# A change to a kernel

A Trainium2 kernel in raw Bass. Each change is traced through the code before it is run; then its result is given, and at the end why.

## The inputs

From the reference program:

~~~python
kernel_name = 'mk_lm_tower_d1_tok_ids512_r4_312ec1'
~~~

The reference program's inputs, by name, type and shape:

~~~text
x: int32 [128, 128]
L0_tok_pos_table: float32 [512, 128]
L0_tok_nest_table: float32 [16, 128]
L0_tok_seg_table: float32 [8, 128]
L0_tok_W: float32 [384, 128]
L0_attn_wq: float32 [128, 8, 64]
L0_attn_bq: float32 [8, 64]
L0_attn_wk: float32 [128, 8, 64]
L0_attn_bk: float32 [8, 64]
L0_attn_wv: float32 [128, 8, 64]
L0_attn_bv: float32 [8, 64]
L0_attn_wo: float32 [8, 64, 128]
L0_attn_bo: float32 [128]
L0_ffn_router_w: float32 [8, 128]
L0_ffn_router_b: float32 [8]
L0_ffn_fc1_w: float32 [8, 512, 128]
L0_ffn_fc1_b: float32 [8, 512]
L0_ffn_fc2_w: float32 [8, 128, 256]
L0_ffn_fc2_b: float32 [8, 128]
~~~

## The kernel

This version passes the check below. Parts that the changes do not touch are left out, as marked.

~~~python
import numpy as np
import concourse.bass as bass
from concourse import mybir
from concourse.alu_op_type import AluOpType as ALU
from contextlib import ExitStack
S = 128
D = 128
HEADS, HD = 8, 64
PAIRS = HEADS // 2
NEST, SEG = 16, 8
PARTS = 3
CODES = PARTS * (NEST + SEG)
EXPERTS, HID = 8, 256
D2 = D + EXPERTS
FC1 = 2 * HID
GB = 4
OB = 2 * GB
BLK = 256
PART = D + 2
ROW = 2 * PART
TOKEN, BASE, TARGET = D + 1, PART, ROW - 1
WEIGHT = (ROW - 2, D)
GOES_TO = (TARGET, TOKEN)
W1ROW = 2 * FC1 + 4
TOPK = 2
HQ = S // 2
PACK = 2 * S + 2 * HQ
LISTS = TOPK * EXPERTS
XBUFS = 8
WBUFS = 4
NEG_INF = -10000000000.0
HUGE = 3.0e38
EPS = 1e-5
LEAD = 64
SW_LEAD = 16
PER_SEQUENCE = ("project", "probsT", "mix", "scale1")
def octet_steps(octets_done):
    steps = []
    def late(*step):
        if step[1] + octets_done * (OB if step[0] in PER_SEQUENCE else 2) >= 0:
            steps.append(step)
    for k in range(OB):
        half, n = k // GB, k % GB
        steps.append(("scores", k))
        steps.append(("query", half + 1, n))
        late("scale1", k - 1)
        steps.append(("max", k))
        steps.append(("key", half + 1, n))
        if octets_done == 0 and k == 0:
            steps.extend(("value", 0, n) for n in range(GB))
            steps.append(("onehot", 2))
        if n == 0:
            steps.append(("embed", half + 2))
        elif n == 1:
            steps.append(("embed_r", half + 2))
        elif n == 2:
            steps.append(("normT", half + 2))
        elif n == 3:
            late("route_ranks", half - 2)
        late("probsT", k - 1)
        late("project", k - 2)
        steps.append(("exp", k, 0))
        late("mix", k - 1)
        if n == 0:
            steps.append(("embed_add", half + 2))
            steps.append(("stats", half + 2))
            late("route_rows", half - 3)
        elif n == 1:
            steps.append(("norm", half + 2))
            late("route_top", half - 2)
        elif n == 2:
            steps.append(("xlo", half + 2))
            late("route_choose", half - 2)
            late("route_norm", half - 1)
        elif n == 3:
            steps.append(("onehot", half + 3))
            late("route_scale", half - 1)
            late("route_weight", half - 2)
        steps.append(("scale0", k))
        if n == 0:
            steps.append(("rstd", half + 2))
            late("scatter", half - 3, 0, GB)
        elif n == 1:
            late("scatter", half - 3, GB, TOPK * GB)
        elif n == 2:
            late("route_rstd", half - 1)
        elif n == 3:
            steps.append(("residual", half + 1))
        if octets_done == 0:
            steps.extend(("pad", n) for n in ((2 * k, 2 * k + 1) if k < GB else (GB + k,)))
            steps.append(("w1_hi", k))
        if octets_done == 1:
            steps.append(("w1_lo", k))
        steps.append(("exp", k, 1))
        steps.append(("value", half + 1, n))
    return steps
FINAL = (
    ((("route_rows", -3), ("route_top", -2), ("route_choose", -2)), (("scatter", -3, 0, 4),)),
# ... lines 99 to 106 left out
def final_steps():
    steps = []
    for k in range(OB):
        steps.append(("scores", k))
        if k < GB:
            steps.append(("query", 1, k))
        steps += [("scale1", k - 1), ("max", k)]
        if k < GB:
            steps.append(("key", 1, k))
        steps += [("probsT", k - 1), ("project", k - 2), ("exp", k, 0), ("mix", k - 1)]
        steps += [*FINAL[k][0], ("scale0", k), *FINAL[k][1], ("exp", k, 1)]
        if k < GB:
            steps.append(("value", 1, k))
    steps += [("scale1", OB - 1), ("route_rows", 0), ("scatter", 0, 0, 4)]
    steps += [("probsT", OB - 1), ("project", OB - 2), ("mix", OB - 1), ("project", OB - 1)]
    steps += [(w, 1) for w in ("route_norm", "route_rstd", "route_logits", "route_top", "route_choose", "route_ranks",
                               "route_apply", "route_weight", "route_rows")]
    return steps + [("scatter", 1, 0, 4), ("scatter", 0, 4, 8), ("scatter", 1, 4, 8)]
def first_steps():
    steps = [(w, 0) for w in ("onehot", "split", "embed", "embed_add", "embed_r", "vtable", "stats", "rstd")] + [("onehot", 1)]
    steps += [("norm", 0), ("normT", 0), ("embed", 1), ("embed_add", 1), ("embed_r", 1), ("xlo", 0), ("bias", 0)]
    behind = ((("stats", 1), ("rstd", 1)), (("norm", 1), ("normT", 1)), (("xlo", 1),), (("residual", 0),))
    for n in range(PAIRS):
        steps += [(w, 0, n) for w in ("query", "key")] + [*behind[n]]
    return steps + [("vsplit", 0)]
def build(nc, a, out, codes_dram, xs, spare, nseq):
    F32, F32R, BF16, I32 = mybir.dt.float32, mybir.dt.float32r, mybir.dt.bfloat16, mybir.dt.int32
    ACT = mybir.ActivationFunctionType
    AX = mybir.AxisListType.X
# ... lines 136 to 138 left out
    NT = nseq * S
    PH = NT // BLK + EXPERTS
    R = NT + BLK
    PR = EXPERTS * (R + BLK)
    TRASH = LISTS + EXPERTS
    ctx = ExitStack()
    with ctx:
        def sb(name, shape, dt=F32):
            return ctx.enter_context(nc.sbuf_tensor(name, shape, dt))
        def sem(name):
            return ctx.enter_context(nc.semaphore(name))
        led = []
        def led_sem(name):
            s = sem(name)
            led.append(s)
            return s
        ident = sb("ident", [128, 128])
        causal = sb("causal", [128, PACK]); triangle = sb("triangle", [128, HQ])
        part_code = sb("part_code", [CODES, 1])
        part_mask = sb("part_mask", [CODES, PARTS + 1])
        small = sb("small", [CODES, 4])
# ... lines 160 to 173 left out
        onehot = [sb(f"onehot{i}", [CODES, GB * S], BF16) for i in range(2)]
        h = [sb(f"h{i}", [S, GB, D2]) for i in range(2)]
        stats = sb("stats", [S, GB, 6]); moments = sb("moments", [S, GB, 2])
# ... lines 177 to 181 left out
        kT = [sb(f"kT{i}", [128, PAIRS, GB * S]) for i in range(2)]
        v = [sb(f"v{i}", [S, GB, HEADS * HD]) for i in range(2)]
        taken = [0, 0]
        def scratch(room, parts, cols, dt=F32):
            at = taken[room]
            n = cols // 2 if dt == BF16 else cols
            taken[room] += n
            t = v[room][0:parts].rearrange("p a b -> p (a b)")[:, at:at + n]
            return t if dt == F32 else t.bitcast(dt)
# ... lines 191 to 200 left out
        masked = [sb(f"masked{i}", [S, HEADS, S]) for i in range(2)]
        v_full_t = masked[1][0:CODES].rearrange("p n k -> p (n k)")[:, 0:HEADS * HD]
        v_rest, v_part = [masked[1][0:CODES].rearrange("p n k -> p (n k)")[:, HEADS * HD:].bitcast(BF16)[:, n * HEADS * HD:(n + 1) * HEADS * HD] for n in range(2)]
        neg_max = [sb(f"neg_max{i}", [S, 2, 4]) for i in range(2)]
        probs = [sb(f"probs{i}", [S, HEADS, S]) for i in range(2)]
        sums = [sb(f"sums{i}", [S, 2, 4]) for i in range(2)]
        inv_sums = [sb(f"inv_sums{i}", [S, 2, 6]) for i in range(2)]
        masked_p = [t[:].rearrange("p n k -> p (n k)")[:, 0:2 * PACK].rearrange("p (e c) -> p e c", e=2) for t in masked]
        probs_p = [t[:].rearrange("p n k -> p (n k)")[:, 0:2 * PACK].rearrange("p (e c) -> p e c", e=2) for t in probs]
        slots = (slice(0, S), slice(S, 2 * S), slice(2 * S, 2 * S + HQ), slice(2 * S + HQ, PACK))
        probsT = sb("probsT", [S, HEADS, S])
# ... lines 212 to 252 left out
        ps = ctx.enter_context(nc.psum_tensor("ps", [128, 8, 512], F32))
        SCORES, PROBST, MIX, QUERY, KEY, VALUE = 0, 2, 4, 5, 6, 7
# ... lines 255 to 259 left out
        moments_ready = led_sem("moments_ready"); normed_ready = led_sem("normed_ready"); normT_full = led_sem("normT_full")
        xhi_ready = led_sem("xhi_ready"); xlo_ready = led_sem("xlo_ready")
        qk_full = led_sem("qk_full"); qk_ready = led_sem("qk_ready"); v_full = led_sem("v_full"); v_ready = led_sem("v_ready")
        scores_full = led_sem("scores_full"); masked_ready = led_sem("masked_ready"); max_ready = led_sem("max_ready")
        probs_ready = led_sem("probs_ready"); pTa_full = led_sem("pTa_full"); pTb_full = led_sem("pTb_full")
        pTa_ready = led_sem("pTa_ready"); pTb_ready = led_sem("pTb_ready"); mix_full = led_sem("mix_full")
        mixT_ready = led_sem("mixT_ready")
# ... lines 267 to 298 left out
        def bank_of(kind, G, opening):
            if not opening:
                return VALUE
            return {"embed": (SCORES, PROBST), "embed_r": (SCORES + 1, PROBST + 1), "normT": (VALUE, MIX)}[kind][G]
        def carry_wait(eng):
            eng.sem_inc(wait_carried, 1)
        XB, H1, H2, YB = [0, 7], [1, 3], [2, 4], [5, 6]
        @block.sync
        def _(sp):
# ... lines 308 to 328 left out
            def load_codes(G, par):
                sp.wait_ge(onehot_ready, LEAD + G - 1)
                sp.dma_start(code_rows[par][0:PARTS * NEST], codes_dram[0:1, bass.ds(G * GB * S, GB * S)].broadcast_to([PARTS * NEST, GB * S])).then_inc(codes_in[par], 16)
                sp.dma_start(code_rows[par][PARTS * NEST:CODES], codes_dram[1:2, bass.ds(G * GB * S, GB * S)].broadcast_to([PARTS * SEG, GB * S])).then_inc(codes_in[par], 16)
            def pad_pair(n):
                sp.wait_ge(s_pads, n + 1)
                es = slice(2 * (n % 4), 2 * (n % 4) + 2)
                rows = pad_rows[:].rearrange("p n r c -> p n (r c)")
                if n < 2 * 4:
                    front = xs[n // 4][0:EXPERTS * R].rearrange("(e r) c -> e r c", e=EXPERTS)[es, 0:BLK]
                    sp.dma_start(front.rearrange("n (p r) c -> p n (r c)", r=2), rows).then_inc(s_trash, 16)
                    sp.wait_ge(s_trash, 16 * (n + 1))
                else:
                    for k in range(TOPK):
                        idle = xs[k][EXPERTS * R:PR].rearrange("(n p r) c -> p n (r c)", n=EXPERTS, r=2)
                        sp.dma_start(idle[:, es], rows).then_inc(s_trash, 16)
                    sp.wait_ge(s_trash, 16 * (2 * n - 6))
                sp.sem_inc(s_pads_out, 1)
            def octet(o, steps):
                for st in steps:
                    if st == ("scores", 0) and ("onehot", 3) in steps:
                        load_codes(2 * o + 3, 1)
                    if st == ("scores", 4) and ("onehot", 4) in steps:
                        load_codes(2 * o + 4, 0)
                    if st[0] == "pad":
                        pad_pair(st[1])
                    if st[0] == "route_norm":
                        G = 2 * o + st[1]
                        sp.wait_ge(h2_ready, LEAD + GB * (G + 1))
                        for k in range(TOPK):
                            sp.wait_ge(scattered[st[1] % 2][k], SW_LEAD + 16 * GB * (o + (st[1] - st[1] % 2) // 2))
                            carry_wait(sp)
                        sp.dma_start(normed2[st[1] % 2][:, :, BASE:BASE + D], h2[st[1] % 2][:, :, 0:D]).then_inc(h2_stored[st[1] % 2], 16)
            def load_rows(k, i, j):
                sp.wait_ge(added[j], SW_LEAD + 32 * i)
                carry_wait(sp)
                first = sp.value_load(table[0:1, bass.ds(XBUFS * i + j, 1)], min_val=0, max_val=PR - BLK)
                sp.dma_start(xt[j], xs[k][bass.ds(first, BLK)].rearrange("(p r) c -> p r c", r=2)).then_inc(xt_in[j], 16)
            def load_part(i, j, part):
                if part == 0:
                    sp.wait_ge(added[j], SW_LEAD + 32 * i)
                    carry_wait(sp)
                first = sp.value_load(table[0:1, XBUFS * i + j:XBUFS * i + j + 1], min_val=0, max_val=PR - BLK)
                cols = slice(part * PART, (part + 1) * PART)
                rows = xs[1][bass.ds(first, BLK)].rearrange("(p r) c -> p r c", r=2)
                sp.dma_start(xt[j][:, :, cols], rows[:, :, cols]).then_inc((xt_in, base_in)[part][j], 16)
# ... lines 375 to 407 left out
        def _(pool):
            own = [0]
            def link(ins):
                own[0] += 1
                ins.then_inc(p_own, 1)
                pool.wait_ge(p_own, own[0])
# ... lines 414 to 416 left out
            link(pool.affine_select(out=ident[:], in_=ident[:], compare_op=ALU.not_equal, fill=1.0, base=0,
                                    pattern=[[-1, 128]], channel_multiplier=1))
            pool.tensor_scalar(centre[:], ident[:], -1.0 / D, None, ALU.add).then_inc(s_centre, 1)
            link(pool.memset(bias_o[:, D:D2], 0.0))
            link(pool.memset(triangle[:], HUGE))
            link(pool.affine_select(out=triangle[:], in_=triangle[:], compare_op=ALU.is_ge, fill=NEG_INF, base=-HQ,
                                    pattern=[[-1, HQ]], channel_multiplier=1))
            link(pool.affine_select(out=triangle[:], in_=triangle[:], compare_op=ALU.is_ge, fill=HUGE, base=-HQ,
                                    pattern=[[0, HQ]], channel_multiplier=1))
            link(pool.affine_select(out=triangle[:], in_=triangle[:], compare_op=ALU.is_ge, fill=NEG_INF, base=0,
                                    pattern=[[-1, HQ]], channel_multiplier=1))
            for t in (*probs, masked[0]):
                link(pool.memset(t[:].rearrange("p n k -> p (n k)")[:, 2 * PACK:HEADS * S], 0.0))
            link(pool.memset(causal[:], HUGE))
            for n in (1, 3, 4, 5):
                link(pool.tensor_copy(causal[:, n * HQ:(n + 1) * HQ], triangle[:]))
            link(pool.memset(ones[:], 1.0))
# ... lines 434 to 454 left out
            def step(o, st, opening=False):
                kind, i = st[0], st[1]
                if kind == "rstd":
                    G = 2 * o + i
# ... lines 459 to 464 left out
                elif kind == "route_rstd":
                    G = 2 * o + i
# ... lines 467 to 472 left out
                elif kind in ("route_scale", "route_apply"):
                    G = 2 * o + i
# ... lines 475 to 499 left out
                elif kind == "residual":
                    G = 2 * o + i
# ... lines 502 to 521 left out
                elif kind == "route_ranks":
                    G = 2 * o + i
# ... lines 524 to 581 left out
        def _(act):
# ... lines 583 to 602 left out
            def halve(n, z):
                act.wait_ge(x3T_full, LEAD + n + 1)
                act.wait_ge(h2_full, LEAD + n - 1)
                nc.scalar.copy(x3_hi[z], ps[:, XB[z], 0:BLK]).then_inc(x3hi_ready, 1)
            def weights(n, j, e):
                act.wait_ge(actT_ready, LEAD + 2 * (n - WBUFS + 1))
                carry_wait(act)
                act.dma_start(w1_now[j % WBUFS][:].bitcast(F32), w1_parts[:, bass.ds(e, 1)].bitcast(F32).rearrange("p a c -> p (a c)")).then_inc(w1_in[j % WBUFS], 16)
                act.wait_ge(y_ready, LEAD + n - XBUFS + 1)
                nc.scalar.copy(b2_now[j][:], b2_all[:, bass.ds(e * D, D)]).then_inc(b2_ready, 1)
            def block_of(n, j, experts, last=False, ahead=True):
                z = j % 2
                act.wait_ge(h1_full, LEAD + n + 1)
                act.wait_ge(actT_ready, LEAD + 2 * (n - 1))
                for f in range(2):
                    nc.scalar.activation(gate[z][:, f], ps[:, H1[z], f * BLK:(f + 1) * BLK], ACT.Silu,
                                         bias=b1_now[j % WBUFS][:, f:f + 1]).then_inc(gate_ready, 1)
                if ahead:
                    weights(n + WBUFS - 1, (j + WBUFS - 1) % XBUFS, (experts >> (3 * j)) & (EXPERTS - 1))
                if not last:
                    halve(n + 2, z)
            def step(o, st, opening=False):
# ... lines 625 to 651 left out
                elif kind == "exp":
                    b, par, half = OB * o + i, i % 2, st[2]
                    if half == 0:
                        act.wait_ge(max_ready, LEAD + b + 1)
                        act.wait_ge(pTb_full, LEAD + b - 1)
                    for n in range(4):
                        ins = nc.scalar.activation(probs_p[par][:, half, slots[n]], masked_p[par][:, half, slots[n]], ACT.Exp,
                                                   bias=neg_max[par][:, half, n:n + 1], scale=1.0, accum_out=sums[par][:, half, n:n + 1])
                    ins.then_inc(probs_ready if half else exp0_ready, 1)
                elif kind == "probsT":
                    b, gp, j = OB * o + i, (i // GB) % 2, i % GB
# ... lines 663 to 666 left out
                    nc.scalar.activation(probsT[:, 0:4], ps[:, PROBST].rearrange("p (n k) -> p n k", n=4), ACT.Identity,
                                         scale=rstd_now[gp][:, j:j + 1]).then_inc(pTa_ready, 1)
                    act.wait_ge(pTb_full, LEAD + b + 1)
                    nc.scalar.activation(probsT[:, 4:8], ps[:, PROBST + 1].rearrange("p (n k) -> p n k", n=4), ACT.Identity,
                                         scale=rstd_now[gp][:, j:j + 1]).then_inc(pTb_ready, 1)
                elif kind == "route_ranks":
                    G = 2 * o + i
                    act.wait_ge(gap_ready, LEAD + G + 1)
                    act.wait_ge(weight1_ready, LEAD + G)
                    nc.scalar.activation(gap_exp[:], gap[:], ACT.Exp).then_inc(gap_exp_ready, 1)
                elif kind == "w1_hi":
                    act.wait_ge(s_w1, 16)
# ... lines 679 to 704 left out
            def experts_of(i):
                return act.value_load(table_p[0:1, bass.ds(i, 1)], min_val=0, max_val=EXPERTS ** XBUFS - 1)
# ... lines 707 to 719 left out
        def _(dve):
            own = [0]
            def link(ins):
                own[0] += 1
                ins.then_inc(s_dve, 1)
                dve.wait_ge(s_dve, own[0])
            V = nc.vector
# ... lines 727 to 777 left out
            def invert(par, e):
                V.reciprocal(inv_sums[par][:, e, 0:4].rearrange("p (a r) -> p a r", a=2), sums[par][:, e, 0:2].unsqueeze(2).broadcast_to([S, 2, 2]))
                return V.reciprocal(inv_sums[par][:, e, 4:6], sums[par][:, e, 2:4])
            def step(o, st, opening=False, final=False):
# ... lines 782 to 791 left out
                    V.tensor_tensor(h[par][:, :, 0:D], ps[:, bank_of("embed", G, opening)].rearrange("p (j d) -> p j d", j=GB),
                                    pos_emb[:, 0:D].unsqueeze(1).broadcast_to([S, GB, D]), ALU.add).then_inc(embedded, 1)
# ... lines 794 to 797 left out
                elif kind == "stats":
# ... lines 799 to 803 left out
                    dve.wait_ge(bn_done, LEAD + G + 1)
                    carry_wait(dve)
                    for j in range(GB):
                        ins = V.bn_aggr(moments[:, j], stats[:, j])
# ... lines 808 to 821 left out
                elif kind == "xlo":
                    dve.wait_ge(xhi_ready, LEAD + G + 1)
                    V.tensor_tensor(xT_lo[par][:], ps[:, bank_of("normT", G, opening)], xT_hi[par][:].bitcast(F32), ALU.subtract).then_inc(xlo_ready, 1)
                elif kind == "scores":
                    dve.wait_ge(scores_full, LEAD + b + 1)
                    dve.wait_ge(probs_ready, LEAD + b - 1)
                    V.tensor_tensor(masked_p[par], ps[:, SCORES:SCORES + 2, 0:PACK], causal[:].unsqueeze(1).broadcast_to([S, 2, PACK]),
                                    ALU.min).then_inc(masked_ready, 1)
                elif kind == "max":
                    dve.wait_ge(masked_ready, LEAD + b + 1)
                    V.tensor_reduce(neg_max[par][:, :, 0:2], masked_p[par][:, :, 0:2 * S].rearrange("p e (a k) -> p e a k", a=2), AX, ALU.max, negate=True)
                    V.tensor_reduce(neg_max[par][:, :, 2:4], masked_p[par][:, :, 2 * S:PACK].rearrange("p e (a k) -> p e a k", a=2), AX, ALU.max,
                                    negate=True).then_inc(max_ready, 1)
                elif kind == "value":
                    j = st[2]
                    dve.wait_ge(tab_copied, 5)
                    dve.wait_ge(v_full, LEAD + GB * G + j + 1)
                    dve.wait_ge(mix_full, LEAD + GB * (G - 2) + j + 1)
                    V.tensor_tensor(v[par][:, j], ps[:, VALUE], pos_v[:], ALU.add).then_inc(v_ready, 1)
                elif kind == "scale0":
                    dve.wait_ge(exp0_ready, LEAD + b + 1)
                    dve.wait_ge(scaled0, LEAD + (OB * o if final else b - 1))
                    invert(par, 0).then_inc(inv0_ready, 1)
                    if final:
# ... lines 846 to 849 left out
                elif kind == "scale1":
                    dve.wait_ge(probs_ready, LEAD + b + 1)
                    invert(par, 1).then_inc(inv1_ready, 1)
                    dve.wait_ge(inv1_ready, LEAD + b + 1)
# ... lines 854 to 933 left out
            def raw_logits(G, par):
                dve.wait_ge(rstd2_ready, LEAD + G + 1)
                V.tensor_tensor(raw[:], h2[par][:, :, D:D2], rstd2[:].unsqueeze(2).broadcast_to([S, GB, EXPERTS]), ALU.mult).then_inc(raw_ready, 1)
            def apply_norm(o, i, par):
                for k in range(TOPK):
                    dve.wait_ge(scattered[par][k], SW_LEAD + 16 * GB * (o + (i - par) // 2))
                for j in range(GB):
                    ins = V.tensor_scalar(normed2[par][:, j, 0:D], h2[par][:, j, 0:D], moments2[:, j, 0:1], rstd2[:, j:j + 1],
                                          ALU.subtract, ALU.mult)
                ins.then_inc(normed2_ready, 1)
            def add_bias(G):
                dve.wait_ge(raw_ready, LEAD + G + 1)
                dve.wait_ge(top_at_ready, LEAD + G)
                V.tensor_tensor(logits[:], raw[:],
                                bias_r[:].unsqueeze(1).broadcast_to([S, GB, EXPERTS]), ALU.add).then_inc(logits_ready, 1)
            def group_turn(o, i):
                return o + (0 if i >= 0 else -1)
            table_steps = [0]
            def link_table(ins):
                table_steps[0] += 1
                ins.then_inc(table_own, 1)
                dve.wait_ge(table_own, LEAD + table_steps[0])
            def count_blocks():
                dve.wait_ge(ends_ready, LEAD + 1)
                link_table(V.tensor_copy(ends_f[:, :, 0:EXPERTS], ends[:].rearrange("p (k e) -> p k e", k=TOPK)))
                link_table(V.tensor_tensor(tiles_f[:], ends_f[:, :, 0:EXPERTS], region[0:1], ALU.subtract))
                link_table(V.tensor_scalar(tiles_i[:], tiles_f[:], float(BLK - 1), None, ALU.add))
                link_table(V.tensor_scalar(tiles_i[:], tiles_i[:], 8, None, ALU.logical_shift_right))
                link_table(V.tensor_copy(tiles_9[:, :, 0:EXPERTS], tiles_i[:]))
                link_table(V.scalar_tensor_tensor(origin[:], tiles_9[:], float(-BLK), ends_f[:], ALU.mult, ALU.add))
                link_table(V.tensor_tensor(apart[:], origin[:, :, 1:EXPERTS + 1], ends_f[:, :, 0:EXPERTS], ALU.subtract))
# ... lines 965 to 980 left out
            def rest(n, z):
                dve.wait_ge(x3hi_ready, LEAD + n + 1)
                V.tensor_tensor(x3_lo[z], ps[:, XB[z], 0:BLK], x3_hi[z].bitcast(F32), ALU.subtract).then_inc(x3lo_ready, 1)
            def give(k, i, j):
                dve.wait_ge(fc2_full, LEAD + XBUFS * i + j + 1)
                dve.wait_ge(added[j], SW_LEAD + 32 * i)
                dve.wait_ge(based, LEAD + XBUFS * i + j + 1)
                for r in range(2):
                    ins = V.scalar_tensor_tensor(y[j][:, r, 0:D], ps[:, YB[j % 2], r * D:(r + 1) * D], xt[j][:, r, WEIGHT[k]:WEIGHT[k] + 1],
                                                 xt[j][:, r, BASE:BASE + D], ALU.mult, ALU.add)
                ins.then_inc(y_ready, 1)
            def base(k, i, j, apart=False):
                dve.wait_ge(xt_in[j], LEAD + 16 * (i + 1))
                if apart:
                    dve.wait_ge(base_in[j], LEAD + 16)
                dve.wait_ge(b2_ready, LEAD + XBUFS * i + j + 1)
                for r in range(2):
                    ins = V.scalar_tensor_tensor(xt[j][:, r, BASE:BASE + D], b2_now[j][:], xt[j][:, r, WEIGHT[k]:WEIGHT[k] + 1],
                                                 xt[j][:, r, BASE:BASE + D], ALU.mult, ALU.add)
                ins.then_inc(based, 1)
            def block_of(n, j):
                z = j % 2
                dve.wait_ge(h2_full, LEAD + n + 1)
                dve.wait_ge(fc2_full, LEAD + n - 1)
                for f in range(2):
                    dve.wait_ge(gate_ready, LEAD + 2 * n + f + 1)
                    V.scalar_tensor_tensor(actT[z][:, f], ps[:, H2[z], f * BLK:(f + 1) * BLK], b1_now[j % WBUFS][:, 2 + f:3 + f], gate[z][:, f],
                                           ALU.add, ALU.mult).then_inc(actT_ready, 1)
# ... lines 1009 to 1051 left out
        def _(pe):
            T = nc.tensor
# ... lines 1054 to 1083 left out
            def three(dst, w_hi_, w_lo_, x_hi_, x_lo_):
                T.matmul(dst, w_hi_, x_hi_, start=True, stop=False)
                T.matmul(dst, w_hi_, x_lo_, start=False, stop=False)
                return T.matmul(dst, w_lo_, x_hi_, start=False, stop=True)
            def turned(e, n):
                bank = ps[:, PROBST + e].rearrange("p (c a q) -> p a c q", c=2, a=2)
                return bank[:, n, :, HQ:S] if n < 2 else bank[0:HQ, n - 2, :, 0:HQ]
            def step(o, st, opening=False, final=False):
                kind, i = st[0], st[1]
                G, b, par = 2 * o + i, OB * o + i, i % 2
                if kind == "embed":
                    bank = bank_of(kind, G, opening)
                    if not opening:
                        pe.wait_ge(v_ready, LEAD + GB * (G - 1))
                    pe.wait_ge(onehot_ready, LEAD + G + 1)
                    for j in range(GB):
                        ins = T.matmul(ps[:, bank, j * D:(j + 1) * D], onehot[par][:, j * S:(j + 1) * S], code_table[:, 0:D],
                                       start=True, stop=True)
                    ins.then_inc(embed_full, 1)
                elif kind == "embed_r":
                    bank = bank_of(kind, G, opening)
                    if not opening:
                        pe.wait_ge(v_ready, LEAD + GB * (G - 1) + 1)
                    for j in range(GB):
                        ins = T.matmul(ps[:, bank, j * EXPERTS:(j + 1) * EXPERTS], onehot[par][:, j * S:(j + 1) * S], code_table[:, D:D2],
                                       start=True, stop=True)
                    ins.then_inc(embed_r_full, 1)
                elif kind == "normT":
                    bank = bank_of(kind, G, opening)
                    if not opening:
                        pe.wait_ge(v_ready, LEAD + GB * (G - 1) + 2)
                    elif G == 1:
                        pe.wait_ge(s_bias_o, 1)
                    pe.wait_ge(embedded_r, LEAD + G + 1)
# ... lines 1118 to 1121 left out
                elif kind == "query":
                    pair = st[2]
                    if pair == 0:
                        pe.wait_ge(xlo_ready, LEAD + G + 1)
                        if opening:
                            pe.wait_ge(tab_copied, 5)
                    pe.wait_ge(qk_ready, LEAD + 2 * PAIRS * G + 2 * pair - 1)
                    if not opening:
                        pe.wait_ge(h2_ready, LEAD + GB * (G - 1) + pair - 2)
                    cols = slice(pair * 128, (pair + 1) * 128)
                    three(ps[:, QUERY], w_hi[:, 0, cols], w_lo[:, 0, cols], xT_hi[par][:], xT_lo[par][:]).then_inc(qk_full, 1)
                elif kind == "key":
                    pair = st[2]
                    pe.wait_ge(qk_ready, LEAD + 2 * PAIRS * G + 2 * pair)
                    cols = slice(pair * 128, (pair + 1) * 128)
                    three(ps[:, KEY], w_hi[:, 1, cols], w_lo[:, 1, cols], xT_hi[par][:], xT_lo[par][:]).then_inc(qk_full, 1)
                elif kind == "value":
                    j = st[2]
                    pe.wait_ge(v_ready, LEAD + GB * G + j)
                    if type(o) is int and G == 0:
                        if j == 0:
                            pe.wait_ge(xlo_ready, LEAD + 1)
                            pe.wait_ge(s_vtable, 1)
                    elif final:
                        if j == 1:
                            pe.wait_ge(ranks_ready, LEAD + G - 2)
                    elif j == 0:
                        pe.wait_ge(embedded, LEAD + G + 2)
                    elif j == 1:
                        pe.wait_ge(embedded_r, LEAD + G + 2)
                    elif j == 2:
                        pe.wait_ge(xlo_ready, LEAD + G + 2)
                    else:
                        pe.wait_ge(ranks_ready, LEAD + G - 2)
                    T.matmul(ps[:, VALUE], onehot[par][:, j * S:(j + 1) * S], v_table[:], start=True, stop=True).then_inc(v_full, 1)
                elif kind == "vtable":
                    pe.wait_ge(tab_copied, 2)
                    T.matmul(ps[0:CODES, QUERY], tabT_c[:, 0:CODES], w_raw[:, 2], start=True, stop=True).then_inc(tab_full, 1)
                    T.matmul(ps[:, KEY], tabT_c[:, CODES:CODES + S], w_raw[:, 2], start=True, stop=True).then_inc(tab_full, 1)
                elif kind == "scores":
                    j, gp = i % GB, (i // GB) % 2
                    if j == 0:
                        pe.wait_ge(qk_ready, LEAD + 2 * PAIRS * (2 * o + i // GB + 1))
                    pe.wait_ge(masked_ready, LEAD + b)
                    carry_wait(pe)
                    for n in range(4):
                        high, at = n < 2, j * S
                        for c in range(2):
                            for e in range(2):
                                rows, pair = slice(e * HD, (e + 1) * HD), 2 * c + n % 2
                                ins = T.matmul(ps[c * HQ:(c + 1) * HQ, SCORES + e, slots[n]], qT[gp][rows, pair, at + high * HQ:at + high * HQ + HQ],
                                               kT[gp][rows, pair, at:at + (S if high else HQ)], start=True, stop=True)
                    ins.then_inc(scores_full, 1)
                elif kind == "probsT":
                    if type(o) is int and b == 0:
# ... lines 1177 to 1203 left out
                elif kind == "project":
                    if final and i >= GB - 2:
                        pe.wait_ge(qk_ready, LEAD + 2 * OB * (o + 1))
                        pe.wait_ge(h2_ready, LEAD + b)
                    elif i < OB - 2:
# ... lines 1209 to 1214 left out
                    ins.then_inc(project_full, 1)
                elif kind == "route_ranks":
                    if final:
                        pe.wait_ge(v_ready, LEAD + min(GB * (G + 3) + 1, OB * (o + 1)))
                        pe.wait_ge(ranks_ready, LEAD + G)
                    elif i < 0:
                        pe.wait_ge(v_ready, LEAD + GB * (G + 3) + 3)
                    pe.wait_ge(chosen_ready, LEAD + TOPK * (G + 1))
                    n = TOPK * GB * EXPERTS
                    T.matmul(ps[:, VALUE, 0:n], earlier[:], chosen[:].rearrange("p k j e -> p (k j e)"), start=True, stop=True)
                    T.matmul(ps[:, VALUE, n:2 * n], ones[:], chosen[:].rearrange("p k j e -> p (k j e)"), start=True,
                             stop=True).then_inc(ranks_full, 1)
            def rows_in(n, i, j):
                z = j % 2
                pe.wait_ge(xt_in[j], LEAD + 16 * (i + 1))
                pe.wait_ge(x3lo_ready, LEAD + n - 1)
                for r in range(2):
                    ins = T.transpose(ps[:, XB[z], r * S:(r + 1) * S], xt[j][:, r, 0:D], ident[:])
                ins.then_inc(x3T_full, 1)
            def fc1(i, j, side):
                z, bank, full = j % 2, (H1, H2)[side], (h1_full, h2_full)[side]
                for f in range(2):
                    cols = slice(side * HID + f * 128, side * HID + (f + 1) * 128)
                    lows = slice(FC1 + side * HID + f * 128, FC1 + side * HID + (f + 1) * 128)
                    ins = three(ps[:, bank[z], f * BLK:(f + 1) * BLK], w1_now[j % WBUFS][:, cols], w1_now[j % WBUFS][:, lows],
                                x3_hi[z], x3_lo[z])
                ins.then_inc(full, 1)
            def fc2(n, j, e):
                z = j % 2
                pe.wait_ge(actT_ready, LEAD + 2 * (n + 1))
                pe.wait_ge(y_ready, LEAD + n - 1)
                for r in range(2):
                    for half in range(2):
                        ins = T.matmul(ps[:, YB[z], r * D:(r + 1) * D], actT[z][:, half, r * S:(r + 1) * S],
                                       w2[:, bass.ds(e * 2 * D + half * D, D)], start=(half == 0), stop=(half == 1))
                ins.then_inc(fc2_full, 1)
# ... lines 1251 to 1293 left out
def kernel(**i):
# ... lines 1295 to 1316 left out
    a = {k: nc.dram_tensor("in_" + k, v.shape, mybir.dt.from_np(v.dtype), kind="ExternalInput").ap() for k, v in laid.items()}
    tokens = nseq * S
    out = nc.dram_tensor("out_h", (tokens + (LISTS + EXPERTS) * BLK, D), mybir.dt.float32, kind="ExternalOutput").ap()
    xs = [nc.dram_tensor(f"xs{k}", (EXPERTS * (tokens + 2 * BLK) + k * (LISTS + EXPERTS) * BLK, ROW), mybir.dt.float32, kind="Internal").ap()
          for k in range(TOPK)]
    spare = nc.dram_tensor("spare", (2 * TOPK + XBUFS, D), mybir.dt.float32, kind="Internal").ap()
    codes = nc.dram_tensor("codes", (2, (nseq + 2 * OB) * S), mybir.dt.bfloat16, kind="Internal").ap()
# ... lines 1324 to 1327 left out
~~~

## The check

Each version is built for the chip and then run in the instruction-level simulator with its race detector on. The run must end, and the outputs must be finite and agree with the reference within bounds. A version can fail by a data race, a semaphore race, a deadlock, NaN or inf, wrong values, a read of memory that it has not written, or a refusal by the build. The simulator fills memory that was never written with NaN and refuses most reads of bytes that still belong to an earlier tile.

## Change 1, to the kernel above

~~~diff
--- before.py
+++ after.py
@@ -28,8 +28,7 @@
 LISTS = TOPK * EXPERTS
 XBUFS = 8
 WBUFS = 4
-NEG_INF = -10000000000.0
-HUGE = 3.0e38
+MASKED = -1.0e38
 EPS = 1e-5
 LEAD = 64
 SW_LEAD = 16
@@ -41,58 +40,50 @@
             steps.append(step)
     for k in range(OB):
         half, n = k // GB, k % GB
-        steps.append(("scores", k))
         steps.append(("query", half + 1, n))
-        late("scale1", k - 1)
-        steps.append(("max", k))
         steps.append(("key", half + 1, n))
         if octets_done == 0 and k == 0:
             steps.extend(("value", 0, n) for n in range(GB))
             steps.append(("onehot", 2))
+        steps.append(("scores", k))
+        late("scale1", k - 1)
+        steps.append(("max", k))
+        late("probsT", k - 1)
+        steps.append(("value", half + 1, n))
+        late("project", k - 2)
+        steps.append(("exp", k, 0))
         if n == 0:
-            steps.append(("embed", half + 2))
+            steps += [("embed", half + 2), ("embed_add", half + 2)]
         elif n == 1:
-            steps.append(("embed_r", half + 2))
+            steps += [("embed_r", half + 2), ("norm", half + 2)]
         elif n == 2:
             steps.append(("normT", half + 2))
+            late("route_choose", half - 2)
         elif n == 3:
             late("route_ranks", half - 2)
-        late("probsT", k - 1)
-        late("project", k - 2)
-        steps.append(("exp", k, 0))
+            steps.append(("onehot", half + 3))
+        steps += [("exp", k, 1), ("scale0", k)]
         late("mix", k - 1)
         if n == 0:
-            steps.append(("embed_add", half + 2))
-            steps.append(("stats", half + 2))
+            steps += [("stats", half + 2), ("rstd", half + 2)]
             late("route_rows", half - 3)
-        elif n == 1:
-            steps.append(("norm", half + 2))
-            late("route_top", half - 2)
-        elif n == 2:
-            steps.append(("xlo", half + 2))
-            late("route_choose", half - 2)
-            late("route_norm", half - 1)
-        elif n == 3:
-            steps.append(("onehot", half + 3))
-            late("route_scale", half - 1)
-            late("route_weight", half - 2)
-        steps.append(("scale0", k))
-        if n == 0:
-            steps.append(("rstd", half + 2))
             late("scatter", half - 3, 0, GB)
         elif n == 1:
             late("scatter", half - 3, GB, TOPK * GB)
+            late("route_top", half - 2)
         elif n == 2:
+            late("route_norm", half - 1)
             late("route_rstd", half - 1)
+            steps.append(("xlo", half + 2))
         elif n == 3:
+            late("route_scale", half - 1)
+            late("route_weight", half - 2)
             steps.append(("residual", half + 1))
         if octets_done == 0:
             steps.extend(("pad", n) for n in ((2 * k, 2 * k + 1) if k < GB else (GB + k,)))
             steps.append(("w1_hi", k))
         if octets_done == 1:
             steps.append(("w1_lo", k))
-        steps.append(("exp", k, 1))
-        steps.append(("value", half + 1, n))
     return steps
 FINAL = (
     ((("route_rows", -3), ("route_top", -2), ("route_choose", -2)), (("scatter", -3, 0, 4),)),
@@ -107,16 +98,13 @@
 def final_steps():
     steps = []
     for k in range(OB):
-        steps.append(("scores", k))
         if k < GB:
-            steps.append(("query", 1, k))
-        steps += [("scale1", k - 1), ("max", k)]
-        if k < GB:
-            steps.append(("key", 1, k))
-        steps += [("probsT", k - 1), ("project", k - 2), ("exp", k, 0), ("mix", k - 1)]
-        steps += [*FINAL[k][0], ("scale0", k), *FINAL[k][1], ("exp", k, 1)]
+            steps += [("query", 1, k), ("key", 1, k)]
+        steps += [("scores", k), ("scale1", k - 1), ("max", k), ("probsT", k - 1)]
         if k < GB:
             steps.append(("value", 1, k))
+        steps += [("project", k - 2), ("exp", k, 0), ("exp", k, 1), ("mix", k - 1)]
+        steps += [*FINAL[k][0], ("scale0", k), *FINAL[k][1]]
     steps += [("scale1", OB - 1), ("route_rows", 0), ("scatter", 0, 0, 4)]
     steps += [("probsT", OB - 1), ("project", OB - 2), ("mix", OB - 1), ("project", OB - 1)]
     steps += [(w, 1) for w in ("route_norm", "route_rstd", "route_logits", "route_top", "route_choose", "route_ranks",
@@ -153,7 +141,7 @@
             led.append(s)
             return s
         ident = sb("ident", [128, 128])
-        causal = sb("causal", [128, PACK]); triangle = sb("triangle", [128, HQ])
+        causal = sb("causal", [128, PACK], BF16); ident_b = sb("ident_b", [128, 128], BF16); triangle = sb("triangle", [128, HQ])
         part_code = sb("part_code", [CODES, 1])
         part_mask = sb("part_mask", [CODES, PARTS + 1])
         small = sb("small", [CODES, 4])
@@ -205,7 +193,6 @@
         probs = [sb(f"probs{i}", [S, HEADS, S]) for i in range(2)]
         sums = [sb(f"sums{i}", [S, 2, 4]) for i in range(2)]
         inv_sums = [sb(f"inv_sums{i}", [S, 2, 6]) for i in range(2)]
-        masked_p = [t[:].rearrange("p n k -> p (n k)")[:, 0:2 * PACK].rearrange("p (e c) -> p e c", e=2) for t in masked]
         probs_p = [t[:].rearrange("p n k -> p (n k)")[:, 0:2 * PACK].rearrange("p (e c) -> p e c", e=2) for t in probs]
         slots = (slice(0, S), slice(S, 2 * S), slice(2 * S, 2 * S + HQ), slice(2 * S + HQ, PACK))
         probsT = sb("probsT", [S, HEADS, S])
@@ -260,7 +247,7 @@
         moments_ready = led_sem("moments_ready"); normed_ready = led_sem("normed_ready"); normT_full = led_sem("normT_full")
         xhi_ready = led_sem("xhi_ready"); xlo_ready = led_sem("xlo_ready")
         qk_full = led_sem("qk_full"); qk_ready = led_sem("qk_ready"); v_full = led_sem("v_full"); v_ready = led_sem("v_ready")
-        scores_full = led_sem("scores_full"); masked_ready = led_sem("masked_ready"); max_ready = led_sem("max_ready")
+        scores_full = led_sem("scores_full"); max_ready = led_sem("max_ready")
         probs_ready = led_sem("probs_ready"); pTa_full = led_sem("pTa_full"); pTb_full = led_sem("pTb_full")
         pTa_ready = led_sem("pTa_ready"); pTb_ready = led_sem("pTb_ready"); mix_full = led_sem("mix_full")
         mixT_ready = led_sem("mixT_ready")
@@ -346,9 +333,9 @@
                 sp.sem_inc(s_pads_out, 1)
             def octet(o, steps):
                 for st in steps:
-                    if st == ("scores", 0) and ("onehot", 3) in steps:
+                    if st == ("query", 1, 0) and ("onehot", 3) in steps:
                         load_codes(2 * o + 3, 1)
-                    if st == ("scores", 4) and ("onehot", 4) in steps:
+                    if st == ("query", 2, 0) and ("onehot", 4) in steps:
                         load_codes(2 * o + 4, 0)
                     if st[0] == "pad":
                         pad_pair(st[1])
@@ -418,16 +405,18 @@
                                     pattern=[[-1, 128]], channel_multiplier=1))
             pool.tensor_scalar(centre[:], ident[:], -1.0 / D, None, ALU.add).then_inc(s_centre, 1)
             link(pool.memset(bias_o[:, D:D2], 0.0))
-            link(pool.memset(triangle[:], HUGE))
-            link(pool.affine_select(out=triangle[:], in_=triangle[:], compare_op=ALU.is_ge, fill=NEG_INF, base=-HQ,
+            link(pool.memset(triangle[:], 0.0))
+            link(pool.affine_select(out=triangle[:], in_=triangle[:], compare_op=ALU.is_ge, fill=MASKED, base=-HQ,
                                     pattern=[[-1, HQ]], channel_multiplier=1))
-            link(pool.affine_select(out=triangle[:], in_=triangle[:], compare_op=ALU.is_ge, fill=HUGE, base=-HQ,
+            link(pool.affine_select(out=triangle[:], in_=triangle[:], compare_op=ALU.is_ge, fill=0.0, base=-HQ,
                                     pattern=[[0, HQ]], channel_multiplier=1))
-            link(pool.affine_select(out=triangle[:], in_=triangle[:], compare_op=ALU.is_ge, fill=NEG_INF, base=0,
+            link(pool.affine_select(out=triangle[:], in_=triangle[:], compare_op=ALU.is_ge, fill=MASKED, base=0,
                                     pattern=[[-1, HQ]], channel_multiplier=1))
-            for t in (*probs, masked[0]):
+            for t in probs:
                 link(pool.memset(t[:].rearrange("p n k -> p (n k)")[:, 2 * PACK:HEADS * S], 0.0))
-            link(pool.memset(causal[:], HUGE))
+            link(pool.memset(masked[0][:], 0.0))
+            link(pool.tensor_copy(ident_b[:], ident[:]))
+            link(pool.memset(causal[:], 0.0))
             for n in (1, 3, 4, 5):
                 link(pool.tensor_copy(causal[:, n * HQ:(n + 1) * HQ], triangle[:]))
             link(pool.memset(ones[:], 1.0))
@@ -655,7 +644,7 @@
                         act.wait_ge(max_ready, LEAD + b + 1)
                         act.wait_ge(pTb_full, LEAD + b - 1)
                     for n in range(4):
-                        ins = nc.scalar.activation(probs_p[par][:, half, slots[n]], masked_p[par][:, half, slots[n]], ACT.Exp,
+                        ins = nc.scalar.activation(probs_p[par][:, half, slots[n]], ps[:, SCORES + half, slots[n]], ACT.Exp,
                                                    bias=neg_max[par][:, half, n:n + 1], scale=1.0, accum_out=sums[par][:, half, n:n + 1])
                     ins.then_inc(probs_ready if half else exp0_ready, 1)
                 elif kind == "probsT":
@@ -822,15 +811,11 @@
                 elif kind == "xlo":
                     dve.wait_ge(xhi_ready, LEAD + G + 1)
                     V.tensor_tensor(xT_lo[par][:], ps[:, bank_of("normT", G, opening)], xT_hi[par][:].bitcast(F32), ALU.subtract).then_inc(xlo_ready, 1)
-                elif kind == "scores":
+                elif kind == "max":
                     dve.wait_ge(scores_full, LEAD + b + 1)
                     dve.wait_ge(probs_ready, LEAD + b - 1)
-                    V.tensor_tensor(masked_p[par], ps[:, SCORES:SCORES + 2, 0:PACK], causal[:].unsqueeze(1).broadcast_to([S, 2, PACK]),
-                                    ALU.min).then_inc(masked_ready, 1)
-                elif kind == "max":
-                    dve.wait_ge(masked_ready, LEAD + b + 1)
-                    V.tensor_reduce(neg_max[par][:, :, 0:2], masked_p[par][:, :, 0:2 * S].rearrange("p e (a k) -> p e a k", a=2), AX, ALU.max, negate=True)
-                    V.tensor_reduce(neg_max[par][:, :, 2:4], masked_p[par][:, :, 2 * S:PACK].rearrange("p e (a k) -> p e a k", a=2), AX, ALU.max,
+                    V.tensor_reduce(neg_max[par][:, :, 0:2], ps[:, SCORES:SCORES + 2, 0:2 * S].rearrange("p e (a k) -> p e a k", a=2), AX, ALU.max, negate=True)
+                    V.tensor_reduce(neg_max[par][:, :, 2:4], ps[:, SCORES:SCORES + 2, 2 * S:PACK].rearrange("p e (a k) -> p e a k", a=2), AX, ALU.max,
                                     negate=True).then_inc(max_ready, 1)
                 elif kind == "value":
                     j = st[2]
@@ -1094,7 +1079,7 @@
                 if kind == "embed":
                     bank = bank_of(kind, G, opening)
                     if not opening:
-                        pe.wait_ge(v_ready, LEAD + GB * (G - 1))
+                        pe.wait_ge(v_ready, LEAD + GB * (G - 1) + 1)
                     pe.wait_ge(onehot_ready, LEAD + G + 1)
                     for j in range(GB):
                         ins = T.matmul(ps[:, bank, j * D:(j + 1) * D], onehot[par][:, j * S:(j + 1) * S], code_table[:, 0:D],
@@ -1103,7 +1088,7 @@
                 elif kind == "embed_r":
                     bank = bank_of(kind, G, opening)
                     if not opening:
-                        pe.wait_ge(v_ready, LEAD + GB * (G - 1) + 1)
+                        pe.wait_ge(v_ready, LEAD + GB * (G - 1) + 2)
                     for j in range(GB):
                         ins = T.matmul(ps[:, bank, j * EXPERTS:(j + 1) * EXPERTS], onehot[par][:, j * S:(j + 1) * S], code_table[:, D:D2],
                                        start=True, stop=True)
@@ -1111,7 +1096,7 @@
                 elif kind == "normT":
                     bank = bank_of(kind, G, opening)
                     if not opening:
-                        pe.wait_ge(v_ready, LEAD + GB * (G - 1) + 2)
+                        pe.wait_ge(v_ready, LEAD + GB * (G - 1) + 3)
                     elif G == 1:
                         pe.wait_ge(s_bias_o, 1)
                     pe.wait_ge(embedded_r, LEAD + G + 1)
@@ -1143,16 +1128,18 @@
                             pe.wait_ge(xlo_ready, LEAD + 1)
                             pe.wait_ge(s_vtable, 1)
                     elif final:
-                        if j == 1:
+                        if j == 0:
+                            pe.wait_ge(ranks_ready, LEAD + G - 3)
+                        elif j == 2:
                             pe.wait_ge(ranks_ready, LEAD + G - 2)
                     elif j == 0:
+                        pe.wait_ge(ranks_ready, LEAD + G - 3)
+                    elif j == 1:
                         pe.wait_ge(embedded, LEAD + G + 2)
-                    elif j == 1:
+                    elif j == 2:
                         pe.wait_ge(embedded_r, LEAD + G + 2)
-                    elif j == 2:
+                    else:
                         pe.wait_ge(xlo_ready, LEAD + G + 2)
-                    else:
-                        pe.wait_ge(ranks_ready, LEAD + G - 2)
                     T.matmul(ps[:, VALUE], onehot[par][:, j * S:(j + 1) * S], v_table[:], start=True, stop=True).then_inc(v_full, 1)
                 elif kind == "vtable":
                     pe.wait_ge(tab_copied, 2)
@@ -1162,15 +1149,16 @@
                     j, gp = i % GB, (i // GB) % 2
                     if j == 0:
                         pe.wait_ge(qk_ready, LEAD + 2 * PAIRS * (2 * o + i // GB + 1))
-                    pe.wait_ge(masked_ready, LEAD + b)
-                    carry_wait(pe)
+                    pe.wait_ge(probs_ready, LEAD + b)
+                    for e in range(2):
+                        T.matmul(ps[:, SCORES + e, 0:PACK], ident_b[:], causal[:], start=True, stop=False, skip_group_check=True)
                     for n in range(4):
                         high, at = n < 2, j * S
                         for c in range(2):
                             for e in range(2):
                                 rows, pair = slice(e * HD, (e + 1) * HD), 2 * c + n % 2
                                 ins = T.matmul(ps[c * HQ:(c + 1) * HQ, SCORES + e, slots[n]], qT[gp][rows, pair, at + high * HQ:at + high * HQ + HQ],
-                                               kT[gp][rows, pair, at:at + (S if high else HQ)], start=True, stop=True)
+                                               kT[gp][rows, pair, at:at + (S if high else HQ)], start=False, stop=True, skip_group_check=True)
                     ins.then_inc(scores_full, 1)
                 elif kind == "probsT":
                     if type(o) is int and b == 0:
@@ -1215,10 +1203,10 @@
                     ins.then_inc(project_full, 1)
                 elif kind == "route_ranks":
                     if final:
-                        pe.wait_ge(v_ready, LEAD + min(GB * (G + 3) + 1, OB * (o + 1)))
+                        pe.wait_ge(v_ready, LEAD + min(GB * (G + 3) + 2, OB * (o + 1)))
                         pe.wait_ge(ranks_ready, LEAD + G)
                     elif i < 0:
-                        pe.wait_ge(v_ready, LEAD + GB * (G + 3) + 3)
+                        pe.wait_ge(v_ready, LEAD + GB * (G + 4))
                     pe.wait_ge(chosen_ready, LEAD + TOPK * (G + 1))
                     n = TOPK * GB * EXPERTS
                     T.matmul(ps[:, VALUE, 0:n], earlier[:], chosen[:].rearrange("p k j e -> p (k j e)"), start=True, stop=True)
~~~

### Trace

**Step 1. The hunks.**
- `NEG_INF` and `HUGE` give way to `MASKED = -1.0e38`.
- `octet_steps` and `final_steps` are reordered. Query and key come first, value follows probsT, exp half 1 precedes scale0, and mix moves.
- `causal` becomes BF16 and `ident_b` BF16 [128,128] is new.
- `masked_p` and semaphore `masked_ready` go.
- SP triggers move to `("query", 1, 0)` and `("query", 2, 0)`.
- Pool builds an additive mask, memsets all of `masked[0]`, and copies `ident` to `ident_b`.
- ACT exp and DVE max read PSUM banks 0 and 1 directly. The DVE min step goes.
- PE: waits for embed, embed_r, normT, value and route_ranks shift by one. Scores opens each bank with a mask matmul, then accumulates.

**Step 2. Mask values.** After the first select, rows p<64 are all MASKED, and row p≥64 holds 0 where j≤p-64. The second (`base=-HQ`, pattern `[[0, HQ]]`) resets p<64 to 0. The third masks j>p there; for p≥64, p-j≥0 always holds. So both halves are lower triangles. Copies go to columns 64:128, 192:256, 256:320 and 320:384. These are the second halves of slots 0 and 1, and all of slots 2 and 3, matching `at + high * HQ` queries against S or HQ keys. Every row keeps its diagonal, so the maximum is an ordinary score.
Does -1e38 overflow anywhere? BF16 has the fp32 exponent range. Identity times mask sums one -1e38 and zeros. Adding a score and then `neg_max` stays finite, and exp gives 0. An unmasked score is added to 0 and is unchanged.

**Step 3. PSUM accumulation.** `T.matmul(ps[:, SCORES + e, 0:PACK], ident_b[:], causal[:], start=True, stop=False...)` writes 384 fp32 columns, 1536 of 2048 bytes, on all four quadrants. The Trainium skill's PSUM page says a first matmul clears bits of the bank on the quadrants written and sets those of its columns. The 16 later matmuls have `start=False`, and each (bank, c, slot) region is visited once: 2·2·4. All accumulate on set bits, and none clears.
Could the e=0 and e=1 row tiles meet in one bank? They use banks 0 and 1. The full-height mask matmuls precede, and the TensorE page states that matmuls complete in program order. Operands are BF16 SBUF with 384 moving columns: legal.

**Step 4. Who frees the score banks?** Old: `masked_ready`. New: PE `pe.wait_ge(probs_ready, LEAD + b)`. At b=0 it is 64, already met. At b=1 it needs 65, given by `exp(0,1)`. At b=7 it needs seven half-1 exps. ScalarE's queue is strict FIFO, so half 0 is behind that increment too. DVE max reads both banks; exp half 0 waits `max_ready, LEAD + b + 1`, incremented by the second reduce, so DVE and ACT do not read one bank together. DVE max waits `scores_full, LEAD + b + 1`. No overlap of PE, DVE and ACT in banks 0 and 1 remains.
`neg_max[par]` is rewritten at b after `probs_ready, LEAD + b - 1`, that is, after exp(b-2,1). That wait was kept when the min step went.

**Step 5. Does the longer score hold close a cycle?** PE scores(k) needs exp(k-1,1). ACT between exp(k-1,0) and exp(k-1,1) may meet normT (n=2) or route_ranks (n=3). PE issues normT(k-1) before scores(k). The `gap_ready` source depends on route_top (n=1) and route_choose (n=2), earlier in the list. ACT probsT(k-1) stands after exp(k-1,1), and PE issues its probsT after scores(k), which waits for that exp. No cycle here.
In DVE, scale1(k-1) precedes max(k); its `probs_ready` is the same exp that PE needs.

**Step 6. Bank VALUE, ordinary octet.** With o=1, half 0: value(1,0) has G=3 and waits `v_ready` 64+12 and `ranks_ready` 64+0. Then embed has G=4 and waits 64+4·3+1=77, the count after value(1,0). Value j=1 waits `embedded` 64+5, embed 4 done. embed_r waits 78; value j=2 waits `embedded_r`; normT waits 79; value j=3 waits `xlo_ready` 64+5. xlo sits at the end of n=2 in DVE, before any n=3 work, and its xhi comes from ACT's normT, before exp(2,1). route_ranks has i=-2, G=0, and waits 64+16, the count after value(1,3), which now precedes it on PE. The next half's value j=0 has G=4 and waits `ranks_ready` 64+1, exactly that ranking. In octet 0 no ranking runs, and those waits are at or below 64.
Value(0,0..3) at k=0 keep their place before scores 0, with `v_ready` 64 to 67.

**Step 7. Final octet.** Value G=2o+1. j=0 waits `ranks_ready` LEAD+2o-2, the previous octet's last ranking (index 2o-3). j=2 waits LEAD+2o-1, index 2o-2. The ranking i=-2 waits `GB * (G + 3) + 2` = 4(2o+1)+2, after value(1,1). FINAL's entry for it is left out. The old j=1 wait and old +1 count put it in `FINAL[1]`, before value(1,1); in the new list value(1,1) precedes `FINAL[1]` and value(1,2) follows. The counts agree. For i=-1 the min gives 8(o+1), all values, as before.

**Step 8. QUERY bank and query-first order.** query(k) waits `h2_ready` LEAD+8o+k-2: project(k-3), issued and drained in step k-1. At k=2, o=0 it is 64. `qk_ready` for pair 0 asks 8G-1, from the previous step's query. So moving query ahead of scores needs nothing from step k. qT is rewritten for group 2 at k=4, when scores(0..3) are already issued; the copy's own wait is left out (`step`).
scores(4) needs `qk_ready` for group 1, whose copies finish at step 3.

**Step 9. SP triggers.** `("query", 1, 0)` occurs at k=0 and `("query", 2, 0)` at k=4. onehot 3 and 4 are in the octet list at k=3 and 7, and absent from the final list. Same points as before, one instance each. onehot(half+3) overwrites the buffer value(half+1,3) reads; that value now precedes it in the list, so a wait on it is easier to meet.

**Step 10. New reads: `ident_b`, `causal` on PE.** Does anything order Pool's setup before scores(0)? Each write is in `link`, which waits for completion, before Pool's steps. Pool's rstd(0) comes later in its program, and norm, normT, xlo, query and `qk_ready, LEAD + 8` follow in the step list. The wait of norm on rstd is in left-out lines. The printed lines show no path around rstd. The `ident` copy follows its linked select.

**Step 11. masked, mix, carry_wait.** `masked[0]` is now zeroed whole, where formerly min wrote columns 0:768. Setup users of that front, if any, are left out; the printed alias `v_full_t`/`v_rest` is `masked[1]`. The removed `carry_wait(pe)` only increments `wait_carried`; both waits still precede the first matmul. scale0 before mix(k-1) needs exp0(k), which depends on max(k) and probsT(k-1), not on mix(k-1). SBUF shrinks: causal loses 768 bytes, ident_b adds 256.

**Step 12. Weighing.** No certain fault appeared. The riskiest new access is exp reading banks 0 and 1 while PE wants to refill them; `pe.wait_ge(probs_ready, LEAD + b)` closes it. What remains open is Pool's wider memset and left-out waits. The forecast is a pass.

Verdict before the run: it passes the check (chance of passing: 74 in 100).

### Result

The version passed the check. It also gave the right result on a Trainium2 chip.

## Why change 1 passed

A near version read memory that it had not written, or went out of bounds:

~~~text
RuntimeError: Attempt to read data for sbuf tensor masked0 (id: 55) accessed memory that's partially uninitialized
~~~

From that version to this one:

~~~diff
--- before.py
+++ after.py
@@ -413,6 +413,7 @@
             link(pool.affine_select(out=triangle[:], in_=triangle[:], compare_op=ALU.is_ge, fill=MASKED, base=0,
                                     pattern=[[-1, HQ]], channel_multiplier=1))
-            for t in (*probs, masked[0]):
+            for t in probs:
                 link(pool.memset(t[:].rearrange("p n k -> p (n k)")[:, 2 * PACK:HEADS * S], 0.0))
+            link(pool.memset(masked[0][:], 0.0))
             link(pool.tensor_copy(ident_b[:], ident[:]))
             link(pool.memset(causal[:], 0.0))
~~~

The easiest break is in the storage that the change stops filling. Before it, columns 0:768 of `masked[0]` (2 × `PACK` = 768 of 1024) were written by the DVE `ALU.min` into `masked_p[par]` at even `par`, and Pool zeroed only the tail, `2 * PACK:HEADS * S`. The change moves the mask into the PSUM banks and deletes that min, so the score path no longer writes the front.

`link(pool.memset(masked[0][:], 0.0))` now writes all 1024 columns. The near version differs only there: it still loops over `(*probs, masked[0])` and zeroes columns 768:1024. Its message names `masked0` as "partially uninitialized", which fits bytes of the front left unwritten. Some reader of `masked0` therefore remains; it is not printed and the message does not name it. The deciding rule is the check's: most reads of bytes never written are refused, and this one was.

The score path holds by printed lines. The mask matmul has `start=True` over 384 columns and all four quadrants, and the 16 score matmuls have `start=False`. By the Trainium skill's PSUM page they then add where the bits are set. `pe.wait_ge(probs_ready, LEAD + b)` keeps PE out of both banks until exp has read them. The pass shows no race there, and the version also gave the right result on the chip.

The trace in hindsight. The forecast was right. Steps 3 and 4 decided it for the score banks: one opening write per bank, 16 accumulating matmuls on set bits, and the refill held behind exp half 1. Step 11 met the line that the near version lacks and recorded that min had written columns 0:768. It did not conclude that, with the min gone, part of the front would stay unwritten without this memset, and step 12 listed it as an open doubt; the two runs show that zeroing the tail alone is not enough. Steps 7, 8, 10 and 11 rested in part on left-out lines (`FINAL`, the qT copy's wait, norm's wait on rstd, users of the masked front). The pass settles these in the simulator. One remark in step 6 is false: value(0,0..3) do not keep a place before scores 0. In the old list `steps.append(("scores", k))` came first, ahead of them, and the change moves it behind them. The slip does not touch the verdict, because the printed waits of these values do not name a semaphore that scores 0 or exp raises.

To carry over. When a change removes the instruction that filled a buffer but keeps the buffer, check that some write still covers every byte that a remaining reader takes; a memset sized for the old writer's leftover columns is no longer enough.
